# Final token group of the last chunk: its home load, expert-sum add and output store are split into two halves

A Trainium2 kernel in raw Bass, reviewed for correctness before it was run.

## The reference

~~~python
import numpy as np
import jax
import jax.numpy as jnp
def _softmax(x, axis=-1):
    return jax.nn.softmax(x, axis=axis)
def _gelu(x):
    return jax.nn.gelu(x, approximate=True)
def _silu(x):
    return jax.nn.silu(x)
def _sigmoid(x):
    return jax.nn.sigmoid(x)
def _layernorm(x, axis=-1, eps=1e-05):
    m = jnp.mean(x, axis=axis, keepdims=True)
    v = jnp.var(x, axis=axis, keepdims=True)
    return (x - m) / jnp.sqrt(v + eps)
def _scatter_add(tgt, idx, src, axis=0):
    return tgt.at[idx].add(src)
def _segment_sum(src, seg, n):
    return jax.ops.segment_sum(src, seg, n)
kernel_name = 'mk_adj_ffn_d1_adj_r2_e0c368'
def setup_inputs(seed: int=0):
    np.random.seed(seed)
    _w = jnp.asarray
    def _rec_inputs():
        import jax
        import jax.numpy as jnp
        _gk = jax.random.key(seed)
        x = -0.0003929 + 0.9999 * jax.random.normal(jax.random.fold_in(_gk, 1), (128, 64, 128), jnp.float32)
        _w = (1.0 + jnp.arange(64, dtype=jnp.float32)) ** (-0.5)
        _w = _w / _w.mean()
        _pij = jnp.clip(0.0625 * _w[:, None] * _w[None, :], 0.0, 1.0)
        _a = jax.random.uniform(jax.random.fold_in(_gk, 2), (64, 64)) < _pij
        _a = jnp.logical_or(_a, jnp.swapaxes(_a, -1, -2))
        _a = jnp.logical_or(_a, jnp.eye(64, dtype=bool))
        _af = _a.astype(jnp.float32)
        _af = _af * jax.random.uniform(jax.random.fold_in(_gk, 3), (64, 64), jnp.float32, 0.05, 1)
        adj = _af
        return (x, adj)
    x, adj = _rec_inputs()
    def _L0_gnn_setup():
        import jax, jax.numpy as jnp
        import numpy as np
        EPS = 1e-05
        def _batchnorm(x, gamma, beta):
            mu = jnp.mean(x, axis=0)
            var = jnp.var(x, axis=0)
            return (x - mu) * jax.lax.rsqrt(var + EPS) * gamma + beta
        key = jax.random.key(seed)
        ks = jax.random.split(key, 4)
        b, n, d, h, o = (32, 1024, 128, 256, 128)
        features = jax.random.normal(ks[0], (b, n, d), dtype=jnp.float32)
        A = jax.random.uniform(ks[1], (n, n), dtype=jnp.float32)
        lim1 = float(np.sqrt(6.0 / (d + h)))
        W1 = jax.random.uniform(ks[2], (h, d), minval=-lim1, maxval=lim1, dtype=jnp.float32)
        b1 = jnp.zeros((h,), jnp.float32)
        lim2 = float(np.sqrt(6.0 / (h + o)))
        W2 = jax.random.uniform(ks[3], (o, h), minval=-lim2, maxval=lim2, dtype=jnp.float32)
        b2 = jnp.zeros((o,), jnp.float32)
        g1 = jnp.ones((h,), jnp.float32)
        be1 = jnp.zeros((h,), jnp.float32)
        g2 = jnp.ones((o,), jnp.float32)
        be2 = jnp.zeros((o,), jnp.float32)
        return {'features': features, 'A': A, 'W1': W1, 'b1': b1, 'g1': g1, 'be1': be1, 'W2': W2, 'b2': b2, 'g2': g2, 'be2': be2}
    _L0_gnn_all = _L0_gnn_setup()
    _L0_gnn_in = {k: v for k, v in _L0_gnn_all.items() if k in ('W1', 'b1', 'g1', 'be1', 'W2', 'b2', 'g2', 'be2')}
    del _L0_gnn_all
    def _L0_ffn_setup():
        import jax, jax.numpy as jnp
        import numpy as np
        N_EXPERTS = 8
        TOP_K = 2
        key = jax.random.key(seed)
        ks = jax.random.split(key, 5)
        B, T, C, E, H = (8, 1024, 128, 8, 341)
        scale = 1.0 / np.sqrt(C)
        return {'x': jax.random.normal(ks[0], (B, T, C), dtype=jnp.float32), 'router_w': jax.random.normal(ks[1], (E, C), dtype=jnp.float32) * scale, 'w1': jax.random.normal(ks[2], (E, H, C), dtype=jnp.float32) * scale, 'w2': jax.random.normal(ks[3], (E, C, H), dtype=jnp.float32) * (1.0 / np.sqrt(H)), 'w3': jax.random.normal(ks[4], (E, H, C), dtype=jnp.float32) * scale}
    _L0_ffn_all = _L0_ffn_setup()
    _L0_ffn_in = {k: v for k, v in _L0_ffn_all.items() if k in ('router_w', 'w1', 'w2', 'w3')}
    del _L0_ffn_all
    return {'x': x, 'adj': adj, 'L0_gnn_W1': _L0_gnn_in['W1'], 'L0_gnn_b1': _L0_gnn_in['b1'], 'L0_gnn_g1': _L0_gnn_in['g1'], 'L0_gnn_be1': _L0_gnn_in['be1'], 'L0_gnn_W2': _L0_gnn_in['W2'], 'L0_gnn_b2': _L0_gnn_in['b2'], 'L0_gnn_g2': _L0_gnn_in['g2'], 'L0_gnn_be2': _L0_gnn_in['be2'], 'L0_ffn_router_w': _L0_ffn_in['router_w'], 'L0_ffn_w1': _L0_ffn_in['w1'], 'L0_ffn_w2': _L0_ffn_in['w2'], 'L0_ffn_w3': _L0_ffn_in['w3']}
def reference(x, adj, L0_gnn_W1, L0_gnn_b1, L0_gnn_g1, L0_gnn_be1, L0_gnn_W2, L0_gnn_b2, L0_gnn_g2, L0_gnn_be2, L0_ffn_router_w, L0_ffn_w1, L0_ffn_w2, L0_ffn_w3):
    import jax
    import jax.numpy as jnp
    def _L0_gnn_ref(features, A, W1, b1, g1, be1, W2, b2, g2, be2):
        import jax, jax.numpy as jnp
        import numpy as np
        EPS = 1e-05
        def _batchnorm(x, gamma, beta):
            mu = jnp.mean(x, axis=0)
            var = jnp.var(x, axis=0)
            return (x - mu) * jax.lax.rsqrt(var + EPS) * gamma + beta
        b, n, d = features.shape
        A_norm = A + jnp.eye(n, dtype=A.dtype)
        deg = jnp.sum(A_norm, axis=0) + jnp.sum(A_norm, axis=1) - jnp.diagonal(A_norm)
        dinv = jax.lax.rsqrt(deg)
        A_hat = A_norm * dinv[:, None] * dinv[None, :]
        agg = jnp.einsum('nm,bmd->bnd', A_hat, features)
        x = agg.reshape(-1, d)
        h = jax.nn.relu(_batchnorm(x @ W1.T + b1, g1, be1))
        out = h @ W2.T + b2
        out = _batchnorm(out, g2, be2)
        return out.reshape(b, n, -1)
    def _L0_ffn_ref(x, router_w, w1, w2, w3):
        import jax, jax.numpy as jnp
        import numpy as np
        N_EXPERTS = 8
        TOP_K = 2
        B, T, C = x.shape
        flat = x.reshape(-1, C)
        logits = flat @ router_w.T
        probs = jax.nn.softmax(logits, axis=-1)
        topk_probs, topk_idx = jax.lax.top_k(probs, TOP_K)
        topk_probs = topk_probs / (jnp.sum(topk_probs, axis=-1, keepdims=True) + 1e-09)
        onehot = jax.nn.one_hot(topk_idx, N_EXPERTS, dtype=flat.dtype)
        gates = jnp.einsum('nk,nke->ne', topk_probs, onehot)
        h1 = jnp.einsum('nc,ehc->neh', flat, w1)
        h3 = jnp.einsum('nc,ehc->neh', flat, w3)
        h = jax.nn.silu(h1) * h3
        y = jnp.einsum('neh,ech->nec', h, w2)
        out = jnp.einsum('ne,nec->nc', gates, y)
        return out.reshape(B, T, C)
    x = x + _L0_gnn_ref(_layernorm(x, axis=-1), adj, L0_gnn_W1, L0_gnn_b1, L0_gnn_g1, L0_gnn_be1, L0_gnn_W2, L0_gnn_b2, L0_gnn_g2, L0_gnn_be2)
    x = x + _L0_ffn_ref(_layernorm(x, axis=-1), L0_ffn_router_w, L0_ffn_w1, L0_ffn_w2, L0_ffn_w3)
    return x
_drawn_inputs = setup_inputs
def setup_inputs(seed=0):
    import zlib
    import numpy as np
    out = dict(_drawn_inputs(seed))
    spreads = {'L0_gnn_b1': (0.0, 0.1),
     'L0_gnn_g1': (1.0, 0.2),
     'L0_gnn_be1': (0.0, 0.1),
     'L0_gnn_b2': (0.0, 0.1),
     'L0_gnn_g2': (1.0, 0.2),
     'L0_gnn_be2': (0.0, 0.1)}
    factors = {}
    for name, (base, spread) in spreads.items():
        noise = np.random.default_rng([zlib.crc32(name.encode()), seed]).standard_normal(out[name].shape)
        drawn = base * np.exp(spread * noise) if base else spread * noise
        out[name] = jnp.asarray(drawn.astype(out[name].dtype))
    for name, factor in factors.items():
        out[name] = (out[name] * factor).astype(out[name].dtype)
    return out
~~~

## The kernel before

This version passed the check below.

Parts that the change does not touch are left out, as marked.

~~~python
import concourse.bass as bass
from concourse import mybir
from contextlib import ExitStack
P = 128
B, N, C = 128, 64, 128
TOK = B * N
T = TOK // P
GT = 4
GR = T // GT
GC = GT * P
XPARTS = ((0, 2), (2, 6), (6, 16))
RG = 8
HID = 256
HALVES = HID // P
E, TOPK, HF = 8, 2, 341
EPS = 1e-5
ACT_TILES = 2
CHUNKS = (16, 32, 16)
RING = 8
UNIT = 2
UNITS = RING // UNIT
SLOTS = tuple(-(-(TOPK * nt + E - 1) // RING) * RING for nt in CHUNKS)
NS = sum(SLOTS)
ROW = C + 2
HA = 342
HB = 2 * HF - HA
PAD = 512 - HA
KC = 114
KJ = (KC, KC, HF - 2 * KC)
def build(nc, x, adj, gw1, gw2, gvec, rw, w13, w2, out):
    f32, f32r, i32 = mybir.dt.float32, mybir.dt.float32r, mybir.dt.int32
    ACT, ALU, AX = mybir.ActivationFunctionType, mybir.AluOpType, mybir.AxisListType.X
    ds = bass.ds
    V, S = nc.vector, nc.scalar
    chunk0 = [sum(CHUNKS[:c]) for c in range(len(CHUNKS))]
    slot0 = [sum(SLOTS[:c]) for c in range(len(CHUNKS))]
    NTX, NSX = max(CHUNKS), max(SLOTS)
    G = [t // GT for t in chunk0] + [GR]
    MID = (G[1] + G[2]) // 2
    PARTS = ((0, G[1]), (G[1], MID), (MID, G[2]), (G[2], GR))
    sent = [nc.dram_tensor(f"sent{c}", [s * P, ROW], f32, kind="Internal").ap() for c, s in enumerate(SLOTS)]
    back = nc.dram_tensor("back", [SLOTS[0] * P, C], f32, kind="Internal").ap()
    home = [None] + [nc.dram_tensor(f"home{c}", [TOPK * CHUNKS[c] * P, C], f32, kind="Internal").ap()
                     for c in range(1, len(CHUNKS))]
    with ExitStack() as ctx:
        def sb(name, shape, dt=f32):
            return ctx.enter_context(nc.sbuf_tensor(name, shape, dt))
        def sem(name):
            return ctx.enter_context(nc.semaphore(name))
        xs = sb("xs", [P, T, C])
        big = sb("big", [P, 2 * TOK + 2 * T])
        hid = [big[:, h * TOK:(h + 1) * TOK] for h in range(HALVES)]
# ... lines 53 to 75 left out
        at[0] = lists_at
        tmp = [part(E * NTX) for _ in range(5)]
        pair = [part(TOPK * E * NTX), arena[:, lists_at:lists_at + TOPK * E * NTX]]
        ran = part(E * NTX + 1)
        def home_of(g):
            return big[:, (g - G[1]) * GT * TOPK * C:(g - G[1] + 1) * GT * TOPK * C].rearrange(
                "p (t k c) -> p t k c", k=TOPK, c=C)
        ident, ones = sb("ident", [P, P]), sb("ones", [P, P])
        blk, ahat = sb("blk", [P, P]), sb("ahat", [P, P])
# ... lines 85 to 89 left out
        st6 = sb("st6", [P, T, 6])
        hst = sb("hst", [P, HALVES, GR * 6])
        ost = sb("ost", [P, GR * 6])
        mean, rstd, nmr = sb("mean", [P, T]), sb("rstd", [P, T]), sb("nmr", [P, T])
        rv, rs, rt = sb("rv", [P, T]), sb("rs", [P, T]), sb("rt", [P, T])
# ... lines 95 to 99 left out
        gate2 = sb("gate2", [P, T])
        idx = sb("idx", [P, TOPK, T], i32)
        etab = sb("etab", [1, NS], i32)
        soi = etab[:, 0:NSX]
        dest = sb("dest", [P, RING], i32)
        sm = sb("sm", [P, 6, NTX])
        cnt = sb("cnt", [P, 4, E])
        cnti = sb("cnti", [P, 2, E], i32)
        before = sb("before", [P, P])
        ps = ctx.enter_context(nc.psum_tensor("ps", [P, 8, 512], f32))
        psA = [ps[:, b, :] for b in (0, 1)]
        psH = [ps[:, 2 + 2 * b:4 + 2 * b, :] for b in (0, 1)]
        psT = [ps[:, b, :] for b in (2, 3, 1)]
        psZ = [ps[:, b, :] for b in (4, 5)]
        psL = [ps[:, b, :] for b in (6, 7)]
        psR = ps[:, 0, :]
        flat = ps[:, :, :].rearrange("p b n -> p (b n)")
        ps13 = [flat[:, 1024 * b + PAD:1024 * b + PAD + 2 * HF] for b in (0, 1)]
        psz = ps[:, 4, 0:P]
        psh = ps[0:KC, 5, 0:3 * P]
        psy = [ps[:, b, 0:2 * C] for b in (6, 7)]
        x_in = [sem(f"x_in{q}") for q in range(len(XPARTS))]
        adj_in, par_in, par2_in = sem("adj_in"), sem("par_in"), sem("par2_in")
        stage13_in, stage2_in = sem("stage13_in"), sem("stage2_in")
        zeroed, blanked = sem("zeroed"), sem("blanked")
        consts, cleared = sem("consts"), sem("cleared")
        split = sem("split")
        stat_ok = sem("stat_ok")
        dseq = sem("dseq")
        root_in, root_out = sem("root_in"), sem("root_out")
        adj_col, adj_sc, adj_T, adj_ok = sem("adj_col"), sem("adj_sc"), sem("adj_T"), sem("adj_ok")
        nmr_ok, f_act = sem("nmr_ok"), sem("f_act")
        f_ready, agg_mm, agg_ev = sem("f_ready"), sem("agg_mm"), sem("agg_ev")
        hid_mm, hid_ev = sem("hid_mm"), sem("hid_ev")
        bn1_ok, bn2_ok, relu_ok = sem("bn1_ok"), sem("bn2_ok"), sem("relu_ok")
        out_mm, out_ev = sem("out_mm"), sem("out_ev")
        bnout, outT_mm, x2_ok = sem("bnout"), sem("outT_mm"), sem("x2_ok")
        z_dve = sem("z_dve")
        z_ok, zr_mm, zr_ev, logit_mm = sem("z_ok"), sem("zr_mm"), sem("zr_ev"), sem("logit_mm")
        ex_in, ex_out = sem("ex_in"), sem("ex_out")
        v2_ok, sel_ok, rank_mm = sem("v2_ok"), sem("sel_ok"), sem("rank_mm")
        routed, etab_ok = sem("routed"), sem("etab_ok")
        sent_k0, sent_k1 = [sem(f"sent_k0_{h}") for h in range(2)], sem("sent_k1")
        regate = sem("regate")
        slot_in = [sem(f"slot_in{u}") for u in range(UNITS)]
        slot_out = [sem(f"slot_out{u}") for u in range(UNITS)]
        slot_home = [sem(f"slot_home{u}") for u in range(UNITS)]
        zT_mm, zh_ok, zl_ok = sem("zT_mm"), sem("zh_ok"), sem("zl_ok")
        h13_mm, silu_ok, h_ok = sem("h13_mm"), sem("silu_ok"), sem("h_ok")
        hT_mm, hTh_ok, hTl_ok = sem("hT_mm"), sem("hTh_ok"), sem("hTl_ok")
        y_mm, y_lo, y_ev = sem("y_mm"), sem("y_lo"), sem("y_ev")
        got_k0, got_k1 = [sem(f"got_k0_{h}") for h in range(2)], sem("got_k1")
        dest_ok, summed, added = sem("dest_ok"), sem("summed"), sem("added")
        home_in = {g: sem(f"home_in{g}") for g in range(G[1], GR)}
        stored = sem("stored")
        block = ctx.enter_context(nc.Block())
        @block.sync
        def _(sp):
            xv = x.rearrange("(t p) c -> p t c", p=P)
            def load_x(q):
                a, b = XPARTS[q][0] * GT, XPARTS[q][1] * GT
                sp.dma_start(xs[:, a:b, :], xv[:, a:b, :]).then_inc(x_in[q], 16)
            sp.dma_start(blk[0:N, 0:N], adj).then_inc(adj_in, 16)
            sp.dma_start(blk[N:P, N:P], adj).then_inc(adj_in, 16)
            load_x(0)
            sp.dma_start(gw1s[:, :], gw1).then_inc(par_in, 16)
            sp.dma_start(vec[:, :], gvec).then_inc(par_in, 16)
            for q in range(1, len(XPARTS)):
                load_x(q)
            sp.dma_start(gw2s[:, :, :], gw2.rearrange("(h p) o -> p h o", p=P)).then_inc(par2_in, 16)
            sp.dma_start(rws[:, :], rw).then_inc(par2_in, 16)
            with sp.Fori(0, E) as e:
                sp.wait_ge(split, e * 4 + 1)
                sp.dma_start(st13, w13[:, ds(e * (2 * HF), 2 * HF)]).then_inc(stage13_in, 16)
                sp.dma_start(st2[0:KC, :].rearrange("p (j c) -> p j c", j=3)[:, 0:2, :],
                             w2[ds(e * HF, 2 * KC), :].rearrange("(j p) c -> p j c", p=KC)).then_inc(stage2_in, 16)
                sp.dma_start(st2[0:KJ[2], 2 * C:3 * C], w2[ds(e * HF + 2 * KC, KJ[2]), :]).then_inc(stage2_in, 16)
            def load(c, u, row):
                sp.dma_start(zslot[:, UNIT * u:UNIT * u + UNIT, :],
                             sent[c][ds(row, UNIT * P), :].rearrange("(s p) r -> p s r", p=P)).then_inc(slot_in[u], 16)
            def store_back(u, row, done):
                sp.wait_ge(y_ev, done)
                sp.dma_start(back[ds(row, UNIT * P), :].rearrange("(s p) c -> p s c", p=P),
                             ysl[:, UNIT * u:UNIT * u + UNIT, :]).then_inc(slot_out[u], 16)
            def freed(turn, u):
                sp.wait_ge(y_ev, turn * RING + (u * UNIT + UNIT - RING))
            def rows_sent(c):
                sp.wait_ge(sent_k1, 16 * (chunk0[c] + CHUNKS[c]))
            RP = RING * P
            rows_sent(0)
            for u in range(UNITS):
                load(0, u, u * UNIT * P)
            with sp.Fori(1, SLOTS[0] // RING) as r:
                for u in range(UNITS):
                    store_back(u, r * RP + (u * UNIT - RING) * P, r * RING + (u * UNIT + UNIT - RING))
                    load(0, u, r * RP + u * UNIT * P)
            rows_sent(1)
            for u in range(UNITS):
                store_back(u, (SLOTS[0] - RING + u * UNIT) * P, SLOTS[0] - RING + u * UNIT + UNIT)
                load(1, u, u * UNIT * P)
            with sp.Fori(1, SLOTS[1] // RING) as r:
                for u in range(UNITS):
                    freed(SLOTS[0] // RING + r, u)
                    load(1, u, r * RP + u * UNIT * P)
            rows_sent(2)
            ov = out.rearrange("(t p) c -> p t c", p=P)
            def store(g, groups=1):
                sp.dma_start(ov[:, g * GT:(g + groups) * GT, :], xs[:, g * GT:(g + groups) * GT, :]).then_inc(stored, 16)
            def load_home(g, c):
                rows = home[c][(g - G[c]) * GT * TOPK * P:(g + 1 - G[c]) * GT * TOPK * P, :]
                sp.dma_start(home_of(g), rows.rearrange("(t p k) c -> p t k c", p=P, k=TOPK)).then_inc(home_in[g], 16)
            for r in range(SLOTS[2] // RING):
                for u in range(UNITS if r == 1 else 0):
                    sp.wait_ge(slot_home[u], 32 * (SLOTS[1] // RING))
                for u in range(UNITS):
                    freed((SLOTS[0] + SLOTS[1]) // RING + r, u)
                    load(2, u, r * RP + u * UNIT * P)
                    n = r * UNITS + u - UNITS
                    if 0 <= n < G[2] - G[1]:
                        load_home(G[1] + n, 1)
            sp.wait_ge(got_k1, 16 * CHUNKS[0])
            store(0, G[1])
            for g in range(G[1], G[2]):
                sp.wait_ge(added, g - G[1] + 1)
                store(g)
            for u in range(UNITS):
                sp.wait_ge(slot_home[u], 32 * ((NS - SLOTS[0]) // RING))
            for g in range(G[2], GR):
                load_home(g, 2)
            for g in range(G[2], GR):
                sp.wait_ge(added, g - G[1] + 1)
                store(g)
            sp.wait_ge(stored, 16 * (1 + GR - G[1]))
        @block.gpsimd
        def _(gp):
            gp.memset(blk[0:N, N:P], 0.0).then_inc(cleared, 1)
            gp.memset(blk[N:P, 0:N], 0.0).then_inc(cleared, 1)
            gp.wait_ge(cleared, 2)
            gp.memset(st2, 0.0).then_inc(split, 1)
            gp.memset(blank[:, :], 0.0).then_inc(consts, 1)
            gp.memset(ident[:, :], 0.0).then_inc(consts, 1)
            gp.memset(ones[:, :], 1.0).then_inc(consts, 1)
            gp.iota(revi[:, :], [[-1, E]], base=E, channel_multiplier=0).then_inc(consts, 1)
            gp.iota(soi, [[1, NSX]], base=0, channel_multiplier=0).then_inc(consts, 1)
            gp.wait_ge(consts, 5)
            gp.affine_select(out=ident[:, :], in_=ident[:, :], compare_op=ALU.not_equal, fill=1.0,
                             base=0, pattern=[[-1, P]], channel_multiplier=1).then_inc(consts, 1)
            gp.affine_select(out=before[:, :], in_=blank[:, 0:P], compare_op=ALU.is_gt, fill=-1.0,
                             base=0, pattern=[[1, P]], channel_multiplier=-1).then_inc(consts, 1)
            gp.tensor_copy(rev[:, :], revi[:, :]).then_inc(consts, 1)
            gp.tensor_copy(so[:, :], soi).then_inc(consts, 1)
            gp.iota(blank[:, C + 1:ROW].bitcast(i32), [[0, 1]], base=TOPK * TOK, channel_multiplier=0).then_inc(blanked, 1)
            gp.wait_ge(blanked, 1)
            gp.wait_ge(x_in[-1], 16)
            for c, s in enumerate(SLOTS):
                gp.dma_start(sent[c].rearrange("(p s) r -> p s r", p=P),
                             blank[:, :].unsqueeze(1).broadcast_to([P, s, ROW])).then_inc(zeroed, 16)
            with gp.Fori(0, E) as e:
                gp.wait_ge(stage13_in, e * 16 + 16)
                hi, lo = ds(e * (4 * HF), 2 * HF), ds(e * (4 * HF) + 2 * HF, 2 * HF)
                gp.tensor_copy(w13s[:, hi], st13).then_inc(split, 1)
                gp.wait_ge(split, e * 4 + 2)
                gp.tensor_tensor(w13s[:, lo], st13, w13s[:, hi].bitcast(f32), ALU.subtract).then_inc(split, 1)
                gp.wait_ge(stage2_in, e * 32 + 32)
                parts = w2s[:, ds(e * (6 * C), 6 * C)].rearrange("p (j b c) -> p j b c", j=3, b=2)
                raw = st2[0:KC, :].rearrange("p (j c) -> p j c", j=3)
                gp.tensor_copy(parts[:, :, 0, :], raw).then_inc(split, 1)
                gp.wait_ge(split, e * 4 + 4)
                gp.tensor_tensor(parts[:, :, 1, :], raw, parts[:, :, 0, :].bitcast(f32), ALU.subtract).then_inc(split, 1)
            gp.wait_ge(zeroed, 16 * len(CHUNKS))
            halves = [((t0, t0 + nt // 2), (t0 + nt // 2, t0 + nt)) for t0, nt in zip(chunk0, CHUNKS)]
            done0 = [0, 0]
            for c, nt in enumerate(CHUNKS):
                gp.wait_ge(routed, c + 1)
                for k in range(TOPK):
                    for h, (a, b) in enumerate(halves[c]):
                        if k:
                            gp.wait_ge(sent_k0[h], 16 * done0[h])
                            gp.tensor_copy(zrow[:, a:b, C], gate2[:, a:b]).then_inc(regate, 1)
                        else:
                            done0[h] += b - a
                        gp.iota(zrow[:, a:b, C + 1].bitcast(i32), [[TOPK * P, b - a]],
                                base=(a - chunk0[c]) * TOPK * P + k, channel_multiplier=TOPK).then_inc(dest_ok, 1)
                        if k:
                            gp.wait_ge(regate, 2 * c + h + 1)
                        gp.wait_ge(dest_ok, 4 * c + 2 * k + h + 1)
                        for t in range(a, b):
                            gp.indirect_dma_start(sent[c], bass.IndirectOffsetOnAxis(idx[:, k, t:t + 1], 0),
                                                  zrow[:, t, :], None).then_inc(sent_k1 if k else sent_k0[h], 16)
            gathers = [(k, h, t) for k in range(TOPK) for h, (a, b) in enumerate(halves[0]) for t in range(a, b)]
            def scatter(n, c):
                i = n % RING
                gp.wait_ge(y_ev, SLOTS[0] + n + 1)
                gp.indirect_dma_start(home[c], bass.IndirectOffsetOnAxis(dest[:, i:i + 1], 0),
                                      ysl[:, i, :], None, bounds_check=TOPK * CHUNKS[c] * P - 1,
                                      oob_is_err=False).then_inc(slot_home[i // UNIT], 16)
            for n in range(SLOTS[1]):
# ... lines 297 to 301 left out
                for k, h, t in gathers[max(done, 0):max(due, 0)]:
                    if k and t == halves[0][h][0]:
                        gp.wait_ge(got_k0[h], 16 * (halves[0][h][1] - halves[0][h][0]))
                    gp.indirect_dma_start(xs[:, t, :], None, back, bass.IndirectOffsetOnAxis(idx[:, k, t:t + 1], 0),
                                          compute_op=ALU.add).then_inc(got_k1 if k else got_k0[h], 16)
            for n in range(SLOTS[2]):
                scatter(SLOTS[1] + n, 2)
                if n >= RING and n - RING < 2 * (G[2] - G[1]):
                    g, step = G[1] + (n - RING) // 2, (n - RING) % 2
                    y = home_of(g)
                    if step == 0:
                        gp.wait_ge(home_in[g], 16)
                        gp.tensor_tensor(y[:, :, 0, :], y[:, :, 0, :], y[:, :, 1, :], ALU.add).then_inc(summed, 1)
                    else:
                        gp.wait_ge(summed, g - G[1] + 1)
                        a = xs[:, g * GT:(g + 1) * GT, :]
                        gp.tensor_tensor(a, a, y[:, :, 0, :], ALU.add).then_inc(added, 1)
        @block.scalar
        def _(act):
# ... lines 321 to 326 left out
            def ln_tile(g):
                if g >= RG:
                    act.wait_ge(agg_mm, g - RG + 1)
                for t in range((g + 1) * GT - ACT_TILES, (g + 1) * GT):
                    ins = S.activation(fring[:, t % (RG * GT), :], xs[:, t, :], ACT.Identity,
                                       bias=nmr[:, t:t + 1], scale=rstd[:, t:t + 1])
                ins.then_inc(f_act, 1)
# ... lines 334 to 353 left out
            act.wait_ge(par_in, 32)
            for g in range(GR):
                for q, (a, b) in enumerate(XPARTS):
                    if q >= 2 and g == a - 2:
                        ln_part(q, 2)
                if g + 1 < GR:
                    agg_out(g + 1, (g + 1) % 2, g == 0)
                hid_out(g, g % 2)
                if g + 3 < GR and g + 3 not in [n for a, b in XPARTS for n in (a, a + 1)] and g + 3 >= g2:
                    ln_tile(g + 3)
            root(slice(0, 2))
            act.wait_ge(bn1_ok, 1)
            with act.Fori(0, GR) as g:
                for h in range(HALVES):
                    S.activation(hid[h][:, ds(g * GC, GC)], hid[h][:, ds(g * GC, GC)], ACT.Relu,
# ... lines 369 to 387 left out
            def pair_rows(p, exps_of=None):
                g0, g1 = PARTS[p]
                act.wait_ge(nmr_ok, len(XPARTS) + p + 1)
                for g in range(g0, g1):
                    for t in range(g * GT, (g + 1) * GT - 1):
                        ins = S.activation(zrow[:, t, 0:C], xs[:, t, :], ACT.Identity,
                                           bias=nmr[:, t:t + 1], scale=rstd[:, t:t + 1])
                    ins.then_inc(z_ok, 1)
# ... lines 396 to 458 left out
        def _(dve):
# ... lines 460 to 472 left out
            def rsqrt(dst, cols):
# ... lines 474 to 478 left out
                link(V.scalar_tensor_tensor(rt[:, cols], rt[:, cols], -0.5, a, ALU.mult, ALU.mult))
                link(V.scalar_tensor_tensor(dst, rt[:, cols], 1.5, dst, ALU.add, ALU.mult))
            dve.wait_ge(consts, 9)
            dve.wait_ge(cleared, 2)
            dve.wait_ge(adj_in, 32)
            link(V.tensor_tensor(blk[:, :], blk[:, :], ident[:, :], ALU.add))
            V.tensor_reduce(deg[:, 0:1], blk[:, :], AX, ALU.add).then_inc(adj_sc, 1)
            link(V.tensor_tensor(ahat[:, :], blk[:, :], ident[:, :], ALU.mult))
            link(V.tensor_reduce(deg[:, 1:2], ahat[:, :], AX, ALU.add))
            link(V.tensor_tensor(deg[:, 2:3], deg[:, 0:1], deg[:, 1:2], ALU.subtract))
            dve.wait_ge(adj_col, 1)
            V.tensor_tensor(rv[:, 0:1], psA[0][:, 0:1], deg[:, 2:3], ALU.add).then_inc(root_in, 1)
            rsqrt(deg[:, 3:4], slice(0, 1))
            V.tensor_scalar(blk[:, :], blk[:, :], deg[:, 3:4], None, ALU.mult).then_inc(adj_sc, 1)
            dve.wait_ge(adj_T, 1)
            V.tensor_scalar(ahat[:, :], psA[1][:, 0:P], deg[:, 3:4], None, ALU.mult).then_inc(adj_ok, 1)
            def ln_stats(t0, n):
                cols = slice(t0, t0 + n)
                s = st6[:, cols, :]
                begin(V.tensor_tensor(rs[:, cols], s[:, :, 1], s[:, :, 4], ALU.subtract))
                begin(V.tensor_tensor(mean[:, cols], s[:, :, 1], s[:, :, 4], ALU.add))
                link(V.tensor_tensor(rv[:, cols], s[:, :, 2], s[:, :, 5], ALU.add))
                begin(V.scalar_tensor_tensor(rt[:, cols], rs[:, cols], 0.25, rs[:, cols], ALU.mult, ALU.mult))
                begin(V.tensor_scalar(rv[:, cols], rv[:, cols], 1.0 / C, EPS, ALU.mult, ALU.add))
                link(V.tensor_scalar(mean[:, cols], mean[:, cols], 0.5, None, ALU.mult))
                V.tensor_tensor(rv[:, cols], rt[:, cols], rv[:, cols], ALU.add).then_inc(root_in, 1)
            def ln_scales(t0, n):
                cols = slice(t0, t0 + n)
# ... lines 507 to 509 left out
            def x_stats(q):
                dve.wait_ge(x_in[q], 16)
                for t in range(XPARTS[q][0] * GT, XPARTS[q][1] * GT):
                    ins = V.bn_stats(st6[:, t, :], xs[:, t, :])
                ins.then_inc(stat_ok, 1)
            def ln_group(g):
                if g >= RG:
                    dve.wait_ge(agg_mm, g - RG + 1)
                for t in range(g * GT, (g + 1) * GT - ACT_TILES):
                    ins = V.tensor_scalar(fring[:, t % (RG * GT), :], xs[:, t, :],
                                          mean[:, t:t + 1], rstd[:, t:t + 1], ALU.subtract, ALU.mult)
                ins.then_inc(f_ready, 1)
# ... lines 522 to 526 left out
            for q, (a, b) in enumerate(XPARTS):
# ... lines 528 to 530 left out
                for g in range(a, b):
                    ln_group(g)
                    if q >= 2:
                        hid_stats(g - XPARTS[2][0])
            for g in range(GR - XPARTS[2][0], GR):
                hid_stats(g)
            stats(GR)
            def bn_finish(n, gamma, beta, at, done):
                V.tensor_scalar(rv[:, 0:n], mv[:, 0:n, 1], EPS, None, ALU.add).then_inc(root_in, 1)
                rsqrt(rstd[:, 0:n], slice(0, n))
                link(V.tensor_tensor(bnsc[:, at:at + n], rstd[:, 0:n], gamma, ALU.mult))
# ... lines 542 to 546 left out
            def gout_out(g, b):
                dve.wait_ge(out_mm, g + 1)
                a = gout[:, ds(g * GC, GC)]
                V.tensor_scalar(a, psA[b], b2, None, ALU.add).then_inc(out_ev, 1)
                dve.wait_ge(out_ev, g + 1)
                V.bn_stats(ost[:, ds(g * 6, 6)], a).then_inc(stat_ok, 1)
            with dve.Fori(0, GR // 2) as j:
                gout_out(j * 2, 0)
                gout_out(j * 2 + 1, 1)
            stats(GR)
            link(V.bn_aggr(mv[:, 0, :], ost[:, :]))
            bn_finish(1, g2, be2, 2, bn2_ok)
            def residuals(p):
                g0, g1 = PARTS[p]
                for g in range(g0, g1):
                    dve.wait_ge(outT_mm, g + 1)
                    a = xs[:, g * GT:(g + 1) * GT, :].rearrange("p t c -> p (t c)")
                    V.tensor_tensor(a, psT[g % 3], a, ALU.add).then_inc(x2_ok, 1)
                    if g > g0:
                        row_stats(g - 1)
                row_stats(g1 - 1).then_inc(stat_ok, 1)
                stats(1)
            def row_stats(g):
                dve.wait_ge(x2_ok, g + 1)
                for t in range(g * GT, (g + 1) * GT):
                    ins = V.bn_stats(st6[:, t, :], xs[:, t, :])
                return ins
            def route(c):
# ... lines 575 to 591 left out
                link(V.tensor_tensor(et(m1), over_t(rev[:, :]), over_e(k1), ALU.is_equal))
                link(V.scalar_tensor_tensor(pf, m1, -1e30, d, ALU.mult, ALU.add))
                V.tensor_reduce(v2, te(pf), AX, ALU.max).then_inc(v2_ok, 1)
                dve.wait_ge(v2_ok, c + 1)
# ... lines 596 to 598 left out
                link(V.tensor_tensor(et(m2), over_t(rev[:, :]), over_e(k1), ALU.is_equal))
                V.tensor_tensor(both, m1, m2, ALU.add).then_inc(sel_ok, 1)
                rank, tot = psR[:, 0:n], psR[:, n:2 * n]
                cn, cum, off = (cnt[:, i, :] for i in range(3))
# ... lines 603 to 606 left out
                dve.wait_ge(ex_out, 2 * c + 2)
                begin(V.tensor_reduce(s, te(ex), AX, ALU.add))
                dve.wait_ge(rank_mm, c + 1)
                link(V.tensor_tensor_scan(ran[:, 1:n + 1], ones[:, 0:1].broadcast_to([P, n]), tot, 0.0, ALU.mult, ALU.add))
                begin(V.scalar_tensor_tensor(den, s, 1e-9, e2, ALU.mult, ALU.add))
                link(V.tensor_tensor(cn, ends, starts, ALU.subtract))
                begin(V.tensor_scalar(den, den, 1.0, None, ALU.add))
                link(V.tensor_scalar(cnti[:, 0, :], cn, float(P - 1), None, ALU.add))
                begin(V.reciprocal(gate1, den))
                link(V.tensor_scalar(cnti[:, 1, :], cnti[:, 0, :], P.bit_length() - 1, None, ALU.arith_shift_right))
                begin(V.tensor_tensor(gate2[:, t0:t0 + nt], e2, gate1, ALU.mult))
                link(V.tensor_tensor_scan(cum, ones[:, 0:E], cnti[:, 1, :], 0.0, ALU.mult, ALU.add))
                begin(V.tensor_tensor(pf, rank, ran[:, 1:n + 1], ALU.add))
                link(V.tensor_tensor(off, cum, cnti[:, 1, :], ALU.subtract))
                begin(V.tensor_tensor(cmp, so[0:1, 0:ns].unsqueeze(2).broadcast_to([1, ns, E]),
                                      cum[0:1, :].unsqueeze(1).broadcast_to([1, ns, E]), ALU.is_ge))
                link(V.scalar_tensor_tensor(off, off, float(P), starts, ALU.mult, ALU.subtract))
                begin(V.tensor_reduce(so_e[:, 0:ns], cmp, AX, ALU.add))
                link(V.tensor_tensor(et(pf), et(pf), over_t(off), ALU.add))
                with nc.allow_low_precision(reason="places are whole numbers below 2**24"):
                    V.tensor_scalar(etab[0:1, slot0[c]:slot0[c] + ns], so_e[:, 0:ns], float(E - 1), None,
                                    ALU.min).then_inc(etab_ok, 1)
                    link(V.tensor_tensor(places.rearrange("p k (e t) -> p k e t", t=nt),
                                         m12.rearrange("p k (e t) -> p k e t", t=nt),
                                         et(pf).unsqueeze(1).broadcast_to([P, TOPK, E, nt]), ALU.mult))
                    V.tensor_reduce(idx[:, :, t0:t0 + nt], places.rearrange("p k (e t) -> p k t e", t=nt),
                                    AX, ALU.add).then_inc(routed, 1)
            link(V.memset(ran[:, 0:1], 0.0))
            def pair_rows(p):
# ... lines 636 to 638 left out
                for t in range(g0 * GT + GT - 1, g1 * GT, GT):
                    V.tensor_scalar(zrow[:, t, 0:C], xs[:, t, :], mean[:, t:t + 1], rstd[:, t:t + 1],
                                    ALU.subtract, ALU.mult).then_inc(z_dve, 1)
            pair_rows(0)
            pair_rows(1)
            route(0)
            pair_rows(2)
            pair_rows(3)
            route(1)
            route(2)
            dve.wait_ge(routed, len(CHUNKS))
            link(V.memset(hsl[:, :, HF:3 * KC], 0.0))
            def z_lo(g, i):
                dve.wait_ge(zh_ok, g + 1)
                V.tensor_tensor(zTl[:, i % 2, :], psz, zTh[:, i % 2, :].bitcast(f32), ALU.subtract).then_inc(zl_ok, 1)
            def gated(g, i):
                dve.wait_ge(silu_ok, g + 1)
                V.tensor_tensor(hsl[:, i % 2, 0:HF], ps13[i % 2][:, HF:2 * HF], sil[:, i % 2, :], ALU.mult).then_inc(h_ok, 1)
            def hT_lo(g, i):
                dve.wait_ge(hTh_ok, g + 1)
                V.tensor_tensor(hTl[:, i % 2, :], psh, hTh[:, i % 2, :].bitcast(f32), ALU.subtract).then_inc(hTl_ok, 1)
            def y_out(g, i):
                dve.wait_ge(y_lo, g + 1)
                V.tensor_copy(dest[:, i:i + 1], zslot[:, i, C + 1:ROW].bitcast(i32))
                V.scalar_tensor_tensor(ysl[:, i, :], psy[i % 2][:, 0:C], zslot[:, i, C:C + 1], ysl[:, i, :],
                                       ALU.mult, ALU.add).then_inc(y_ev, 1)
            z_lo(0, 0)
            for g in range(RING):
                z_lo(g + 1, g + 1)
                gated(g, g)
                if g >= 1:
                    hT_lo(g - 1, g - 1)
                if g >= 2:
                    y_out(g - 2, g - 2)
            with dve.Fori(1, NS // RING - 1) as r:
                for i in range(RING):
                    g = r * RING + i
                    z_lo(g + 1, i + 1)
                    gated(g, i)
                    hT_lo(g - 1, i - 1)
                    y_out(g - 2, (i - 2) % RING)
            for i in range(RING + 2):
                g = NS - RING + i
                if i < RING - 1:
                    z_lo(g + 1, i + 1)
                if i < RING:
                    gated(g, i)
                if i < RING + 1:
                    hT_lo(g - 1, i - 1)
                y_out(g - 2, (i - 2) % RING)
            dve.wait_ge(added, G[2] - G[1])
            for g in range(G[2], GR):
                y = home_of(g)
                dve.wait_ge(home_in[g], 16)
                link(V.tensor_tensor(y[:, :, 0, :], y[:, :, 0, :], y[:, :, 1, :], ALU.add))
                a = xs[:, g * GT:(g + 1) * GT, :]
                V.tensor_tensor(a, a, y[:, :, 0, :], ALU.add).then_inc(added, 1)
        @block.tensor
        def _(pe):
            mm = nc.tensor.matmul
            pe.wait_ge(adj_sc, 1)
            mm(psA[0][:, 0:1], blk[:, :], ones[:, 0:1], start=True, stop=True).then_inc(adj_col, 1)
            pe.wait_ge(adj_sc, 2)
            nc.tensor.transpose(psA[1][:, 0:P], blk[:, :], ident[:, :]).then_inc(adj_T, 1)
            pe.wait_ge(adj_ok, 1)
            pe.wait_ge(par_in, 32)
            def agg(g, b, ring, first=False):
                pe.wait_ge(f_ready, g + 1)
                pe.wait_ge(f_act, g + 1)
                if not first:
                    pe.wait_ge(agg_ev, g - 1)
                for u in range(GT):
                    ins = mm(psA[b][:, u * P:(u + 1) * P], fring[:, ring + u, :], ahat[:, :], start=True, stop=True)
                ins.then_inc(agg_mm, 1)
            def hidden(g, b, first=False):
                pe.wait_ge(agg_ev, g + 1)
                if not first:
                    pe.wait_ge(hid_ev, g * 2 - 2)
                for h in range(HALVES):
                    mm(psH[b][:, h, :], gw1s[:, h * P:(h + 1) * P], aggT[:, b, :], start=True, stop=True).then_inc(hid_mm, 1)
            agg(0, 0, 0, True)
            for g in range(GR):
                if g + 1 < GR:
                    agg(g + 1, (g + 1) % 2, (g + 1) * GT % (RG * GT), g == 0)
                hidden(g, g % 2, g < 2)
            pe.wait_ge(par2_in, 32)
            def graph_out(g, b):
                pe.wait_ge(out_ev, g - 1)
                for h in range(HALVES):
                    pe.wait_ge(relu_ok, g * 2 + (h + 1))
                    ins = mm(psA[b], gw2s[:, h, :], hid[h][:, ds(g * GC, GC)], start=(h == 0), stop=(h == HALVES - 1))
                ins.then_inc(out_mm, 1)
            for g in range(2):
                pe.wait_ge(relu_ok, 2 * g + 2)
                for h in range(HALVES):
                    ins = mm(psA[g], gw2s[:, h, :], hid[h][:, g * GC:(g + 1) * GC], start=(h == 0), stop=(h == HALVES - 1))
                ins.then_inc(out_mm, 1)
            with pe.Fori(1, GR // 2) as j:
                graph_out(j * 2, 0)
                graph_out(j * 2 + 1, 1)
            def back_to_rows(*groups):
                for g in range(*groups):
                    pe.wait_ge(bnout, g + 1)
                    if g >= 3:
                        pe.wait_ge(x2_ok, g - 2)
                    for u in range(GT):
                        ins = nc.tensor.transpose(psT[g % 3][:, u * P:(u + 1) * P],
# ... lines 746 to 761 left out
            def ranks(c):
# ... lines 763 to 767 left out
                mm(psR[:, n:2 * n], ones[:, :], tmp[3][:, 0:n], start=True, stop=True).then_inc(rank_mm, 1)
            def columns(p, c, rows=None, ranks_of=None):
                g0, g1 = PARTS[p]
                if c >= 2:
                    pe.wait_ge(routed, c - 1)
                for g in range(g0, g1):
                    z_cols(g, g % 2, g < 2)
                    if g > g0:
                        logits(g - 1, (g - 1) % 2, c)
                    if rows is not None and g == g0:
                        back_to_rows(*rows)
                    if ranks_of is not None and g == g0 + 1:
                        ranks(ranks_of)
                logits(g1 - 1, (g1 - 1) % 2, c)
            back_to_rows(0, G[1] + 3)
            columns(0, 0, rows=(G[1] + 3, MID))
            back_to_rows(MID, MID + 3)
            columns(1, 1, ranks_of=0)
            back_to_rows(MID + 3, G[2] + 2)
            columns(2, 1, rows=(G[2] + 2, GR))
            columns(3, 2, ranks_of=1)
            ranks(2)
# ... lines 790 to 845 left out
            HR = RING // 2
# ... lines 847 to 877 left out
def kernel(x, adj, L0_gnn_W1, L0_gnn_b1, L0_gnn_g1, L0_gnn_be1, L0_gnn_W2, L0_gnn_b2, L0_gnn_g2, L0_gnn_be2,
# ... lines 879 to 899 left out
    args = [nc.dram_tensor(k, v.shape, mybir.dt.from_np(v.dtype), kind="ExternalInput").ap() for k, v in arrays.items()]
    out = nc.dram_tensor("out_rows", (TOK, C), mybir.dt.float32, kind="ExternalOutput").ap()
# ... lines 902 to 905 left out
~~~

## The change

The last group of rows sits on the kernel's tail: its expert results are loaded home, summed over the two experts, added to the residual and stored in sequence. The change cuts that group into two halves of two tiles each. Each half has its own load and completion semaphore (`home_in[GR - 1]` and a new `home_end`), so the second half's load and the first half's store overlap with the vector adds. The other groups of the last chunk keep the whole-group path, through a shared helper `add_home`.

~~~diff
--- before.py
+++ after.py
@@ -150,8 +150,9 @@
         y_mm, y_lo, y_ev = sem("y_mm"), sem("y_lo"), sem("y_ev")
         got_k0, got_k1 = [sem(f"got_k0_{h}") for h in range(2)], sem("got_k1")
         dest_ok, summed, added = sem("dest_ok"), sem("summed"), sem("added")
         home_in = {g: sem(f"home_in{g}") for g in range(G[1], GR)}
+        home_end = sem("home_end")
         stored = sem("stored")
         block = ctx.enter_context(nc.Block())
         @block.sync
         def _(sp):
@@ -223,14 +224,23 @@
                 sp.wait_ge(added, g - G[1] + 1)
                 store(g)
             for u in range(UNITS):
                 sp.wait_ge(slot_home[u], 32 * ((NS - SLOTS[0]) // RING))
-            for g in range(G[2], GR):
+            for g in range(G[2], GR - 1):
                 load_home(g, 2)
-            for g in range(G[2], GR):
+            for t, there in ((0, home_in[GR - 1]), (GT // 2, home_end)):
+                row = ((GR - 1 - G[2]) * GT + t) * TOPK * P
+                rows = home[2][row:row + GT // 2 * TOPK * P, :]
+                sp.dma_start(home_of(GR - 1)[:, t:t + GT // 2],
+                             rows.rearrange("(t p k) c -> p t k c", p=P, k=TOPK)).then_inc(there, 16)
+            for g in range(G[2], GR - 1):
                 sp.wait_ge(added, g - G[1] + 1)
                 store(g)
-            sp.wait_ge(stored, 16 * (1 + GR - G[1]))
+            for h in range(2):
+                sp.wait_ge(added, GR - 1 - G[1] + h + 1)
+                t = NTX - GT + h * GT // 2
+                sp.dma_start(ov[:, t:t + GT // 2, :], xs[:, t:t + GT // 2, :]).then_inc(stored, 16)
+            sp.wait_ge(stored, 16 * (2 + GR - G[1]))
         @block.gpsimd
         def _(gp):
             gp.memset(blk[0:N, N:P], 0.0).then_inc(cleared, 1)
             gp.memset(blk[N:P, 0:N], 0.0).then_inc(cleared, 1)
@@ -686,14 +696,17 @@
                 if i < RING + 1:
                     hT_lo(g - 1, i - 1)
                 y_out(g - 2, (i - 2) % RING)
             dve.wait_ge(added, G[2] - G[1])
-            for g in range(G[2], GR):
-                y = home_of(g)
+            def add_home(y, a):
+                link(V.tensor_tensor(y[:, :, 0, :], y[:, :, 0, :], y[:, :, 1, :], ALU.add))
+                V.tensor_tensor(a, a, y[:, :, 0, :], ALU.add).then_inc(added, 1)
+            for g in range(G[2], GR - 1):
                 dve.wait_ge(home_in[g], 16)
-                link(V.tensor_tensor(y[:, :, 0, :], y[:, :, 0, :], y[:, :, 1, :], ALU.add))
-                a = xs[:, g * GT:(g + 1) * GT, :]
-                V.tensor_tensor(a, a, y[:, :, 0, :], ALU.add).then_inc(added, 1)
+                add_home(home_of(g), xs[:, g * GT:(g + 1) * GT, :])
+            for t, there in ((0, home_in[GR - 1]), (GT // 2, home_end)):
+                dve.wait_ge(there, 16)
+                add_home(home_of(GR - 1)[:, t:t + GT // 2], xs[:, NTX - GT + t:NTX - GT + t + GT // 2, :])
         @block.tensor
         def _(pe):
             mm = nc.tensor.matmul
             pe.wait_ge(adj_sc, 1)
~~~

## The check

The check is the build for the chip, then a run in the instruction-level simulator with its race detector on. The run must end, and the outputs must be finite and agree with the reference within bounds. The ways it can end:

A. it passes
B. a data race: two accesses to the same memory (SBUF, PSUM or DRAM) that nothing orders, a PSUM bank conflict among them
C. a semaphore race: a wait that different increments can meet, or an increment or clear that is not ordered with a wait and can change what the wait sees
D. deadlock or hang: instructions wait on each other for ever, whether the build finds the cycle, the simulator stops, or the run times out
E. NaN or inf turns up in an output or on the way
F. wrong values: finite, but they differ from the reference by more than the check allows
G. a read of memory that was never written or still holds another tile's data, or an access out of bounds
H. the build refuses the kernel: no space, an operand or instruction that the hardware rules do not allow, or a check of the builder such as low-precision accumulation
I. the chip stops the program with an error

## The review, before the run

**Constants.** T = 64, GT = 4, GR = 16 and CHUNKS = (16, 32, 16). So chunk0 = [0, 16, 48] and G = [0, 4, 12, 16]. The last group is 15, which owns tiles 60 to 63. `NTX, NSX = max(CHUNKS), max(SLOTS)` makes NTX 32.

**Counts, safe.**
- `added`: GpSimd gives 8 (groups 4 to 11), Vector gives 3 for groups 12 to 14, then 2 for the halves. SP waits for 9 to 11, then `GR - 1 - G[1] + h + 1`, which is 12 and 13.
- Vector starts its increments only after `dve.wait_ge(added, G[2] - G[1])`, so the two producers of `added` do not mix.
- `stored`: 1 + 8 + 3 + 2 = 14 DMAs. The final wait is 16 * (2 + 16 - 4) = 16 * 14.
- `home_in[15]` and `home_end` receive 16 each and are each waited for at 16. Separate semaphores keep partial DMA completions apart.

**Home loads, safe.** `row` is (12 + t) * 256, giving rows 3072 to 3584 and 3584 to 4096. `home[2]` has 2 * 16 * 128 = 4096 rows. The destination `home_of(GR - 1)[:, t:t + GT // 2]` covers tiles 0–1 and then 2–3 of group 15's own region in `big`. Both loads follow the `slot_home` waits, as before.

**Same-engine order, safe.** In `add_home` the first sum keeps its `link`, as in the earlier code, so the second add reads a finished `y[:, :, 0, :]`.

**Least trusted place: the tile index of the residual.** The old code addressed group 15 as `xs[:, g * GT:(g + 1) * GT, :]`, tiles 60 to 63. The new Vector code uses `xs[:, NTX - GT + t:NTX - GT + t + GT // 2, :]`. NTX - GT is 28, so the halves are tiles 28–29 and 30–31, which belong to group 7. The store has the same base, `t = NTX - GT + h * GT // 2`, for both `xs` and `ov`. The base that matches group 15 is T - GT = 60. NTX is the largest chunk's tile count, used to size scratch, and not the total.

Group 7 lies in chunk 1. SP has already issued `store(7)`, a DMA reading `xs[:, 28:32, :]` and writing `ov[:, 28:32, :]`. Its completion only increments `stored`, and the sole wait on `stored` is SP's last line. Two conflicts follow:
- Vector's in-place add writes `xs` tiles 28 to 31 while no wait on `stored` orders it after `store(7)`'s read. Vector waits for `added`, `home_in[15]` and `home_end`. None of these is raised by `store(7)` itself; SP issued that store earlier.
- The two half stores write `ov` tiles 28 to 31 again, with no wait on `stored` after `store(7)`'s write of the same DRAM rows. Both DMAs come from SP, but the Trainium skill's page "DMA: Bandwidth & Descriptors" says that sharing a queue or engine does not order writes; only the completion semaphore does.

The old kernel never wrote an `xs` tile after issuing its store, so a wait on `stored` only at the end was enough. The wrong base breaks that.

If the run got past the races, the result would still be bad. `ov` tiles 60 to 63 are never written, so those 512 rows stay at the simulator's NaN fill. Tiles 28 to 31 may also receive group 15's expert sum on top of their own. Those faults appear only when outputs are compared, whereas the race detector acts during the run.

**Build.** One more semaphore is added. Shapes agree at [P, 2, C] for the adds and [P, 2, 2, C] for the loads. Indices 28 to 32 are inside `xs`, so no bounds check fires.

Chances: A 1%, B 70%, C 1%, D 1%, E 18%, F 6%, G 2%, H 1%, I 0%.

Forecast: B

## The result

The version produced NaN or inf.

~~~text
output 0 (128, 64, 128): relative error nan (under 2e-2 is asked for); farthest at (120, 0, 0): nan for -1.3236411809921265; 65536 of 1048576 elements are not finite
~~~

## The repair

A later version passed the same check. Against the failing version:

~~~diff
--- before.py
+++ after.py
@@ -224,26 +224,26 @@
                 sp.wait_ge(added, g - G[1] + 1)
                 store(g)
             for u in range(UNITS):
                 sp.wait_ge(slot_home[u], 32 * ((NS - SLOTS[0]) // RING))
             for g in range(G[2], GR - 1):
                 load_home(g, 2)
             for t, there in ((0, home_in[GR - 1]), (GT // 2, home_end)):
                 row = ((GR - 1 - G[2]) * GT + t) * TOPK * P
                 rows = home[2][row:row + GT // 2 * TOPK * P, :]
-                sp.dma_start(home_of(GR - 1)[:, t:t + GT // 2],
+                sp.dma_start(home_of(GR - 1)[:, t:t + GT // 2, :, :],
                              rows.rearrange("(t p k) c -> p t k c", p=P, k=TOPK)).then_inc(there, 16)
             for g in range(G[2], GR - 1):
                 sp.wait_ge(added, g - G[1] + 1)
                 store(g)
             for h in range(2):
                 sp.wait_ge(added, GR - 1 - G[1] + h + 1)
-                t = NTX - GT + h * GT // 2
+                t = (GR - 1) * GT + h * GT // 2
                 sp.dma_start(ov[:, t:t + GT // 2, :], xs[:, t:t + GT // 2, :]).then_inc(stored, 16)
             sp.wait_ge(stored, 16 * (2 + GR - G[1]))
         @block.gpsimd
         def _(gp):
             gp.memset(blk[0:N, N:P], 0.0).then_inc(cleared, 1)
             gp.memset(blk[N:P, 0:N], 0.0).then_inc(cleared, 1)
             gp.wait_ge(cleared, 2)
             gp.memset(st2, 0.0).then_inc(split, 1)
             gp.memset(blank[:, :], 0.0).then_inc(consts, 1)
@@ -699,19 +699,20 @@
             dve.wait_ge(added, G[2] - G[1])
             def add_home(y, a):
                 link(V.tensor_tensor(y[:, :, 0, :], y[:, :, 0, :], y[:, :, 1, :], ALU.add))
                 V.tensor_tensor(a, a, y[:, :, 0, :], ALU.add).then_inc(added, 1)
             for g in range(G[2], GR - 1):
                 dve.wait_ge(home_in[g], 16)
                 add_home(home_of(g), xs[:, g * GT:(g + 1) * GT, :])
             for t, there in ((0, home_in[GR - 1]), (GT // 2, home_end)):
                 dve.wait_ge(there, 16)
-                add_home(home_of(GR - 1)[:, t:t + GT // 2], xs[:, NTX - GT + t:NTX - GT + t + GT // 2, :])
+                last = (GR - 1) * GT + t
+                add_home(home_of(GR - 1)[:, t:t + GT // 2, :, :], xs[:, last:last + GT // 2, :])
         @block.tensor
         def _(pe):
             mm = nc.tensor.matmul
             pe.wait_ge(adj_sc, 1)
             mm(psA[0][:, 0:1], blk[:, :], ones[:, 0:1], start=True, stop=True).then_inc(adj_col, 1)
             pe.wait_ge(adj_sc, 2)
             nc.tensor.transpose(psA[1][:, 0:P], blk[:, :], ident[:, :]).then_inc(adj_T, 1)
             pe.wait_ge(adj_ok, 1)
             pe.wait_ge(par_in, 32)
~~~

## Which parts matter

Each of these was run through the same check:

- only the part of the repair at lines 233 to 233 (from `sp.dma_start(home_of(GR - 1)[:, t:t + GT // 2],`) of the failing version: produced NaN or inf, as before
- only the part of the repair at lines 240 to 240 (from `t = NTX - GT + h * GT // 2`) of the failing version: gave wrong values ("output 0 (128, 64, 128): relative error 7.321e-02 (under 2e-2 is asked for); farthest at (125, 47, 38): 1.7516589164733887 for -0.3791687488555908")
- only the part of the repair at lines 708 to 708 (from `add_home(home_of(GR - 1)[:, t:t + GT // 2], xs[:, NTX - GT + t:NTX - G`) of the failing version: produced NaN or inf, as before
- the repair without its part at lines 233 to 233 (from `sp.dma_start(home_of(GR - 1)[:, t:t + GT // 2],`) of the failing version: passed the check
- the repair without its part at lines 240 to 240 (from `t = NTX - GT + h * GT // 2`) of the failing version: produced NaN or inf, as before
- the repair without its part at lines 708 to 708 (from `add_home(home_of(GR - 1)[:, t:t + GT // 2], xs[:, NTX - GT + t:NTX - G`) of the failing version: gave wrong values ("output 0 (128, 64, 128): relative error 7.321e-02 (under 2e-2 is asked for); farthest at (125, 47, 38): 1.7516589164733887 for -0.3791687488555908")

## Why

**The fault.** The last group is GR - 1 = 15 and owns tiles 60 to 63. The failing version places its halves with `NTX - GT` instead of `(GR - 1) * GT`. NTX is `max(CHUNKS)` = 32, the largest chunk's tile count, so the base is 28, which is group 7.

The wrong base stands in two places. On SP, `t = NTX - GT + h * GT // 2` gives t = 28 and 30, used for both `ov` and `xs`. On Vector, the residual operand is `xs[:, NTX - GT + t:NTX - GT + t + GT // 2, :]`, tiles 28–29 and then 30–31.

**How the message comes about.** The earlier stores cover tiles 0 to 15 (`store(0, G[1])`), 16 to 47 (groups 4 to 11) and 48 to 59 (`range(G[2], GR - 1)`, groups 12 to 14). The two half stores go to tiles 28 to 31, so nothing writes `ov` tiles 60 to 63.

Those are 4 * 128 = 512 rows of 128 values, 65536 elements, exactly the count reported. Tile 60 starts at row 7680 = 120 * 64, which is (120, 0, 0), the reported position. The NaN is the simulator's fill of an output region that no DMA wrote. No arithmetic made it, and every semaphore count is met.

**Which repair lines matter.**
- The store base, `t = (GR - 1) * GT + h * GT // 2`, removes the NaN. Alone, it turned the result into wrong values, relative error 7.321e-02. The repair without it produced NaN again.
- The add base, `last = (GR - 1) * GT + t`, removes the wrong values. Alone, it still produced NaN. Without it the error was 7.321e-02, farthest at (125, 47, 38). That is row 8047, in tile 62, a row stored without its expert sum.
- The change at line 233, `[:, t:t + GT // 2, :, :]`, has nothing to do with it. Alone it still gave NaN, and the repair without it passed. It only spells out trailing dimensions.
- The part at line 708 also spells out the index on `home_of(GR - 1)`. That was not run apart from the new base, but line 233 shows the same spelling to be harmless there.

Both base changes are needed, and together they cure the fault. They restore the addresses that the earlier kernel used for group 15 through `g * GT`.

**The conflicts with `store(7)`.** The wrong base also makes Vector add into `xs` tiles 28 to 31 after SP has issued `store(7)`, which reads them. It also makes SP write `ov` tiles 28 to 31 a second time. No printed wait before the last line of SP is on the semaphore that `store(7)` raises. No run reported a race.

The part runs come close to separating the two conflicts. With only the store base repaired, the add into tiles 28 to 31 remains, and the result was wrong values. With only the add base repaired, the double store remains, and the result was NaN.

**Not settled.** Why the detector stays silent is not shown. It may count DMAs issued by one engine as ordered: `home_in[15]` is raised by a DMA that SP issues after `store(7)`, and the half stores follow it on SP too.

Which values ended in `ov` tiles 28 to 31 of the failing run is not shown either. They were finite, since all the non-finite elements are accounted for.

## On a chip

By the code, yes: output rows 7680 to 8191 would keep whatever DRAM held before, and the rows of tiles 28 to 31 could carry group 15's expert sum on top of their own. Whether the conflicts with `store(7)` would also do harm is not settled. The Trainium skill's page "DMA: Bandwidth & Descriptors" says that completion is not in order per issuing engine and that a dependent DMA should wait on the first one's semaphore. It also says that each DMA engine's semaphore increment lands only after that engine's earlier writes, so the semaphores of the later home loads may cover `store(7)` if those loads run on all the engines it used. No chip run is shown.

## The review in hindsight

The review named the cause exactly: base 28 instead of 60 in both the add and the store, with 512 rows of `ov` left at NaN. It then chose B over E.

The step that went wrong lies behind "Those faults appear only when outputs are compared, whereas the race detector acts during the run." It took for granted that the detector would object to the two conflicts. The missing order was argued from the lack of a wait on the completion of `store(7)` and, for the double store, from the chip's rule that sharing a queue does not order DMAs. The review did not ask whether the simulator's detector judges order in that way.

The code offered a reason to doubt it. Vector's add waits for `home_in[GR - 1]`, raised by a DMA that SP issues after `store(7)`, and the half stores are issued on SP after it as well. A checker that counts one engine's DMAs as ordered would see no race.

The NaN, by contrast, followed from the store ranges alone: `store(0, G[1])`, the two group loops and the half stores leave tiles 60 to 63 uncovered. That gap, certain from the code, deserved more weight than one that hung on an unstated detector rule.

## What to carry to other kernels

When a loop's last trip is peeled off and split, put the old loop variable's last value into each new index and compare it with the peeled form, for the compute operand and the store separately. Here either base alone left the check failing, one with NaN and the other with wrong values. Add up the ranges of all stores to an output: a block that none of them covers comes back as NaN in the simulator, and the count of non-finite elements together with the reported position helps to find the missing tiles. The simulator's race detector need not report every conflicting pair that lacks a wait on the first DMA's own semaphore.
